# A change to a kernel

A Trainium2 kernel in raw Bass. Each change is traced through the code before it is run; then its result is given, and at the end why.

## The inputs

From the reference program:

~~~python
kernel_name = 'mk_xattn_ffn_d2_seqx_r4_1ad2f1'
~~~

The reference program's inputs, by name, type and shape:

~~~text
x: float32 [32, 256, 256]
ctx_768: float32 [32, 77, 192]
L0_xattn_Wq: float32 [256, 1024]
L0_xattn_Wk: float32 [192, 1024]
L0_xattn_Wv: float32 [192, 1024]
L0_xattn_Wo: float32 [1024, 256]
L0_xattn_bo: float32 [256]
L0_ffn_w_gate: int32 [768, 256]
L0_ffn_w_up: int32 [768, 256]
L0_ffn_w_down: int32 [256, 768]
L1_xattn_Wq: float32 [256, 1024]
L1_xattn_Wk: float32 [192, 1024]
L1_xattn_Wv: float32 [192, 1024]
L1_xattn_Wo: float32 [1024, 256]
L1_xattn_bo: float32 [256]
L1_ffn_rhs: float32 [256, 256]
~~~

## The kernel

This version passes the check below. Parts that the changes do not touch are left out, as marked.

~~~python
from contextlib import ExitStack
import numpy as np
import concourse.bass as bass
from concourse import mybir
ALU = mybir.AluOpType
ACT = mybir.ActivationFunctionType
F32 = mybir.dt.float32
F32R = mybir.dt.float32r
F16 = mybir.dt.float16
I32 = mybir.dt.int32
AX_X = mybir.AxisListType.X
P = 128
HEADS, DH = 16, 64
UNITS = 4
HPU = HEADS // UNITS
PPU = HPU // 2
EPS = 1e-5
INT8_MAX = 127.0
MAGIC = 1.5 * 2.0 ** 23
def xattn_ffn_kernel(nc, x, ctx, wq0, wk0, wv0, wo0, bo0, w_gate, w_up, w_down,
                     wq1, wk1, wv1, wo1, bo1, rhs, out):
    B, NQ, D = x.shape
    NK, DC = ctx.shape[1], ctx.shape[2]
    INNER = HEADS * DH
    HID = w_gate.shape[0]
    QT = NQ // P
    KT = D // P
    MT = INNER // P
    HC = HID // P
# ... lines 30 to 36 left out
    NB = 2 * B
    G_SCALE = 0.5 / INT8_MAX
    W_UP = 64.0
    Q_DOWN, O_DOWN = DH ** -0.5 / W_UP, 1.0 / W_UP
# ... lines 41 to 44 left out
    with stack:
        def sb(name, shape, dt, where=stack):
            return where.enter_context(nc.sbuf_tensor(name, shape, dt))
        def sem(name):
            return stack.enter_context(nc.semaphore(name))
# ... lines 50 to 60 left out
        bo_b = [sb(f"bo_b{l}", [P, D], F32) for l in range(2)]
# ... lines 62 to 67 left out
        x_in, xn = (x_pair[:, i, :].rearrange("p (t d) -> p t d", d=D) for i in range(2))
        st1 = sb("st1", [P, QT, 6], F32)
        mv1 = sb("mv1", [P, QT, 2], F32)
        ve1 = sb("ve1", [P, QT], F32)
        rs1 = sb("rs1", [P, QT], F32)
        psum = stack.enter_context(nc.psum_tensor("psum", [P, 8, 512], F32))
# ... lines 74 to 107 left out
        s_x = sem("s_x")
        s_st, s_mv, s_ve, s_rs, s_xn = (sem(f"s_{a}") for a in ("st", "mv", "ve", "rs", "xn"))
# ... lines 110 to 518 left out
        late_raw = sb("late_raw", [P, len(late_items), INNER], F32)
        x_res = sb("x_res", [P, QT, D], F32)
        xT_h = sb("xT_h", [P, KT, NQ], F16)
# ... lines 522 to 530 stand in the diff
        pr = sb("pr", [P, QT, HPU, NK], F32)
        p16 = [sb(f"p16_{i}", [P, QT, 2, HPU, P], F16) for i in range(2)]
        pT = [sb(f"pT_{i}", [P, 2 * HPU, NQ], F16) for i in range(2)]
        oT_h = sb("oT_h", [P, PPU, NQ], F16)
        oT_l = sb("oT_l", [P, PPU, NQ], F16)
        x1 = sb("x1", [P, QT, D], F32)
        st2 = sb("st2", [P, QT, 6], F32)
        mv2 = sb("mv2", [P, QT, 2], F32)
        rs2 = sb("rs2", [P, QT], F32)
        ve2 = sb("ve2", [P, QT], F32)
        x2 = sb("x2", [P, QT, D], F32)
# ... lines 542 to 546 left out
        hT_h = sb("hT_h", [P, HC, NQ], F16)
        hT_l = sb("hT_l", [P, HC, NQ], F16)
        am = sb("am", [P, QT], F32)
# ... lines 550 to 556 stand in the diff
        y = sb("y", [P, QT, D], F32)
# ... lines 558 to 564 stand in the diff
        s_vb = [sem(f"s_vb{g}") for g in range(2)]
        s_xr = sem("s_xr")
        s_y = sem("s_y")
        s_xt, s_xh, s_xl = sem("s_xt"), sem("s_xh"), sem("s_xl")
        s_q, s_qh, s_ql = sem("s_q"), sem("s_qh"), sem("s_ql")
        s_s, s_m = sem("s_s"), sem("s_m")
        s_e = sem("s_e")
        s_r, s_p = sem("s_r"), sem("s_p")
        s_ph, s_pl = sem("s_ph"), sem("s_pl")
        s_pgo = sem("s_pgo")
        s_pt = [sem(f"s_pt{i}") for i in range(2)]
        s_pv, s_oh, s_ol = sem("s_pv"), sem("s_oh"), sem("s_ol")
# ... lines 577 to 586 stand in the diff
        s_kz = sem("s_kz")
        x_src = [x.rearrange("b (t p) d -> b p t d", p=P), mid_d.rearrange("b (t p) d -> b p t d", p=P)]
        y_dst = [mid_d.rearrange("b (t p) d -> b p t d", p=P), out.rearrange("b (t p) d -> b p t d", p=P)]
        def as_f16(bank):
            return bank[:, 0, :].bitcast(F16).rearrange("p (k q) -> p k q", q=NQ)
        def batch_of(ap, b):
# ... lines 593 to 612 stand in the diff
                    if l2 == 0:
                        out.append(("down", 1))
# ... lines 615 to 624 stand in the diff
                return s_x2l, h
            if kind == "turned_q":
                return s_qe, h - 1 - B
            if kind == "gu":
                return s_hf, HC * (h - 1 if k == 0 else h - 2) + k + 1
# ... lines 630 to 661 stand in the diff
            @block.sync
            def _(sp):
                def load_keys(g, at, l):
                    for a in range(2):
                        sp.dma_start(kb[g][a * DH:(a + 1) * DH, :, :, a * NK:(a + 1) * NK].rearrange(
                            "p r m k -> p (r m) k"),
                            keys_d[l][a * DH:(a + 1) * DH, g, :, bass.ds(at, NK)]).then_inc(s_kb[g], 16)
                def load_values(g, at, l):
# ... lines 670 to 683 stand in the diff
                    return e if isinstance(e, int) else sp.snap(e)
                def load_late():
                    for k, item in enumerate(late_items):
                        d, src = late_raw[:, k, :], item[0]
                        if len(src.shape) == 3:
# ... lines 689 to 697 stand in the diff
                    if l0 is not None:
# ... lines 699 to 713 stand in the diff
                            load_keys(1, at_own, l0)
                            if l1 is not None:
                                sp.wait_ge(s_pv, n - 2)
                            load_values(0, at_own, l0)
                        if l0 is not None and u == 2:
                            if ln is not None:
                                sp.wait_ge(s_s, n + 2)
                                load_keys(0, at_next, ln)
# ... lines 722 to 730 stand in the diff
                            if l1 is not None:
                                sp.wait_ge(s_x1, h)
                            load_x(x_res[:, :, :], s_xr, b_own, l0)
                        if like == 0 and u == 3:
                            load_late()
                        if (u == 3 and l2 == 0) or (u == 2 and l2 == 1):
                            sp.wait_ge(*((s_yd, QT * (h - 1)) if l2 == 0 else (s_yq, h - 1 - B)))
# ... lines 738 to 741 left out
            def _(pe):
                def turn(dst, src):
                    for k in range(KT):
                        for t in range(QT):
                            last = pe.transpose(dst[:, k, t * P:(t + 1) * P], src[:, t, k * P:(k + 1) * P],
                                                (ident if src.dtype == F32 else ident16)[:, :])
                    return last
# ... lines 749 to 761 stand in the diff
                def queries(u, l, o):
                    for a in range(PPU):
                        w = slice((u * PPU + a) * P, (u * PPU + a + 1) * P)
                        terms = [(ww, xx, k) for k in range(KT) for ww, xx in
                                 ((wq_h[l], xT_h), (wq_h[l], xT_l), (wq_l[l], xT_h))]
                        for q, (ww, xx, k) in enumerate(terms):
                            last = pe.matmul(o[:, a, :], ww[:, k, w], xx[:, k, :], start=(q == 0),
                                             stop=(q == len(terms) - 1))
                    last.then_inc(s_q, 1)
# ... lines 771 to 795 left out
                def gate_up(c, o):
                    for a, w in ((0, wgT), (1, wuT)):
                        terms = [(k, xx) for k in range(KT) for xx in (x2T_h, x2T_l)]
                        for q, (k, xx) in enumerate(terms):
                            last = pe.matmul(o[:, a, :], w[:, k, c * P:(c + 1) * P], xx[:, k, :], start=(q == 0),
                                             stop=(q == len(terms) - 1))
                    last.then_inc(s_g, 1)
                def down(t, o):
                    terms = [(c, hh) for c in range(HC) for hh in (hT_h, hT_l)]
                    for q, (c, hh) in enumerate(terms):
                        last = pe.matmul(o[:, 0, :], hh[:, c, t * P:(t + 1) * P], wdT[:, c, :], start=(q == 0),
                                         stop=(q == len(terms) - 1))
                    last.then_inc(s_d, 1)
                def quantised(t, o):
                    for k in range(KT):
                        last = pe.matmul(o[:, 0, :], qiT[:, k, t * P:(t + 1) * P], rhs_q[:, k, :], start=(k == 0),
# ... lines 812 to 826 stand in the diff
                    for u in range(UNITS):
                        two, three = (l0 if u >= d else l1 for d in (2, 3))
# ... lines 829 to 865 stand in the diff
                            pe.wait_ge(s_x2l, h)
                            gate_up(0, bank("gu", 0))
                bodies(pe, body)
            @block.scalar
            def _(act):
# ... lines 871 to 880 stand in the diff
                    def tanh_gate(c, b):
                        act.wait_ge(s_g, HC * b + c + 1)
                        act.activation(th[:, c % 2, :], bank("gu", c)[:, 0, :], ACT.Tanh,
                                       scale=G_SCALE).then_inc(s_th, 1)
                    def high_hidden(c):
                        act.wait_ge(s_hf, HC * (h - 2) + c + 1)
                        high(hT_h[:, c, :], hf[:, c % 2, :]).then_inc(s_hh, 1)
# ... lines 888 to 894 stand in the diff
                        if l0 is not None:
                            if l1 is not None or u >= 2:
                                act.wait_ge(s_p, QT * (n + u - 1))
                            act.wait_ge(s_m, n + u + 1)
# ... lines 899 to 934 stand in the diff
                            act.activation(hi, late_raw[:, u, :], ACT.Copy, scale=scale).then_inc(s_lh, 1)
                bodies(act, body)
            @block.vector
# ... lines 938 to 962 stand in the diff
                    def hidden(c):
                        k = HC * (h - 2) + c
                        o = RG[gu0] if c == 0 else bank("gu", c)
                        dve.wait_ge(s_th, k + 1)
                        dve.scalar_tensor_tensor(out=sg[:, c % 2, :], in0=th[:, c % 2, :], scalar=1.0,
                                                 in1=o[:, 0, :], op0=ALU.add, op1=ALU.mult).then_inc(s_sg, 1)
                        dve.wait_ge(s_sg, k + 1)
                        if c >= 2:
                            dve.wait_ge(s_hl, k - 1)
                        dve.scalar_tensor_tensor(out=hf[:, c % 2, :], in0=o[:, 1, :], scalar=HID_SCALE,
                                                 in1=sg[:, c % 2, :], op0=ALU.mult, op1=ALU.mult).then_inc(s_hf, 1)
                    def out_rows(t):
                        dve.wait_ge(s_d, QT * (h - 2) + t + 1)
                        dve.wait_ge(s_yx, h - 1)
                        dve.scalar_tensor_tensor(out=y[:, t, :], in0=bank("down", t)[:, 0, :], scalar=FFN_SCALE,
                                                 in1=y[:, t, :], op0=ALU.mult, op1=ALU.add).then_inc(s_yd, 1)
                    def descale(t):
                        dve.wait_ge(s_a1, QT * (h - 2 - B) + t + 1)
# ... lines 981 to 1066 stand in the diff
                        if l1 == 0 and u == 3:
                            dve.wait_ge(s_x2h, h)
# ... lines 1069 to 1074 stand in the diff
                            dve.scalar_tensor_tensor(out=lo, in0=late_raw[:, u, :], scalar=scale,
                                                     in1=hi, op0=ALU.mult,
                                                     op1=ALU.subtract).then_inc(s_ll, 1)
                bodies(dve, body)
            @block.gpsimd
            def _(pool):
                for t in kb:
# ... lines 1082 to 1134 stand in the diff
        'L1_xattn_Wo', 'L1_xattn_bo', 'L1_ffn_rhs']
_OUTS = [((32, 256, 256), 'float32')]
def kernel(**inputs):
# ... lines 1138 to 1143 left out
    for name in _INS:
        a = _np.ascontiguousarray(inputs[name])
        arrays[f"in_{name}_dram"] = a
        args.append(nc.dram_tensor(f"in_{name}_dram", a.shape, _mybir.dt.from_np(a.dtype), kind="ExternalInput").ap())
    for i, (shape, dtype) in enumerate(_OUTS):
        dt = _mybir.dt.from_np(_np.dtype(dtype))
        args.append(nc.dram_tensor(f"out_{i}_dram", shape, dt, kind="ExternalOutput").ap())
# ... lines 1151 to 1153 left out
~~~

## The check

Each version is built for the chip and then run in the instruction-level simulator with its race detector on. The run must end, and the outputs must be finite and agree with the reference within bounds. A version can fail by a data race, a semaphore race, a deadlock, NaN or inf, wrong values, a read of memory that it has not written, or a refusal by the build. The simulator fills memory that was never written with NaN and refuses most reads of bytes that still belong to an earlier tile. The race detector takes semaphore waits and drains, with what follows from them, as order. Queue order serves between TensorE's matmuls and transposes, except in the row-tile case below; on another engine it does not order a compute instruction's write after an earlier compute instruction's read, whatever the distance. It also counts as data races, when nothing orders them, two engines on one PSUM bank and 32-partition quadrant, reads included; two matmuls from different row tiles of one tiling mode into one bank and quadrant; and two Pool instructions in which different Q7 cores both read or both write the same 16 partitions, the cores being counted from each operand's start partition. A wait on an engine's compute instruction covers its earlier compute instructions. Most reads of SBUF or PSUM bytes last written under another tensor's name are refused, padding included.

## Change 1, to the kernel above

~~~diff
--- before.py
+++ after.py
@@ -522,9 +522,9 @@
         xT_l = sb("xT_l", [P, KT, NQ], F16)
         kb = [sb(f"kb{g}", [P, 2, HALF, 2 * NK], F16) for g in range(2)]
         vb = [sb(f"vb{g}", [NK, 2, 2 * HPU * DH], F16) for g in range(2)]
-        qT_h = sb("qT_h", [P, PPU, NQ], F16)
-        qT_l = sb("qT_l", [P, PPU, NQ], F16)
-        nmax = sb("nmax", [P, QT, HPU], F32)
+        qT_h = [sb(f"qT_h{i}", [P, PPU, NQ], F16) for i in range(2)]
+        qT_l = [sb(f"qT_l{i}", [P, PPU, NQ], F16) for i in range(2)]
+        nmax = [sb(f"nmax{i}", [P, QT, HPU], F32) for i in range(2)]
         ex = [sb(f"ex{i}", [P, QT, HPU, NK], F32) for i in range(2)]
         den = [sb(f"den{i}", [P, QT, HPU], F32) for i in range(2)]
         rden = [sb(f"rden{i}", [P, QT, HPU], F32) for i in range(2)]
@@ -550,7 +550,6 @@
         lsc = sb("lsc", [P, QT], F32)
         linv = sb("linv", [P, QT], F32)
         q_a = sb("q_a", [P, QT, D], F32)
-        q_b = sb("q_b", [P, QT, D], F32)
         q_i = sb("q_i", [P, QT, D], F16)
         qiT = sb("qiT", [P, KT, NQ], F16)
         ya = sb("ya", [P, QT, D], F32)
@@ -558,7 +557,7 @@
         SC = psum[:, 0:2, 0:HPU * NK]
         OV = psum[:, 4, :].rearrange("p (a q) -> p a q", q=NQ)
         OA = psum[:, 5, :].rearrange("p (t d) -> p t d", d=D)
-        RG = [psum[:, 6 + i, :].rearrange("p (a q) -> p a q", q=NQ) for i in range(2)]
+        RG = [psum[:, i, :].rearrange("p (a q) -> p a q", q=NQ) for i in (6, 7, 2, 3)]
         s_late = sem("s_late")
         s_lh, s_ll = sem("s_lh"), sem("s_ll")
         s_kb = [sem(f"s_kb{g}") for g in range(2)]
@@ -577,10 +576,12 @@
         s_oa = sem("s_oa")
         s_xb, s_x1 = sem("s_xb"), sem("s_x1")
         s_st2, s_mv2, s_ve2, s_rs2, s_x2 = (sem(f"s_{a}") for a in ("st2", "mv2", "ve2", "rs2", "x2"))
+        s_xgo, s_x2go = sem("s_xgo"), sem("s_x2go")
+        s_stgo, s_st2go = sem("s_stgo"), sem("s_st2go")
         s_xt2, s_x2h, s_x2l = sem("s_xt2"), sem("s_x2h"), sem("s_x2l")
         s_g, s_th, s_sg, s_hf, s_hh, s_hl = (sem(f"s_{a}") for a in ("g", "th", "sg", "hf", "hh", "hl"))
         s_d, s_yd = sem("s_d"), sem("s_yd")
-        s_am, s_ls, s_li, s_qa, s_qb, s_qi = (sem(f"s_{a}") for a in ("am", "ls", "li", "qa", "qb", "qi"))
+        s_am, s_ls, s_li, s_qa, s_qi = (sem(f"s_{a}") for a in ("am", "ls", "li", "qa", "qi"))
         s_yx, s_yq = sem("s_yx"), sem("s_yq")
         s_qt, s_qe = sem("s_qt"), sem("s_qe")
         s_a1, s_ya = sem("s_a1"), sem("s_ya")
@@ -593,20 +594,20 @@
             return ap[bass.ds(b, 1)].rearrange("o p t d -> (o p) t d")
         def layer_of(g):
             return None if g < 0 or g >= NB else g // B
-        def uses(l2, l1, l0, ln):
+        def uses(l2, l1, l0, ln, lnn):
             out = []
             for u in range(UNITS):
-                if l0 is not None and (u < UNITS - 1 or ln is not None):
+                if l0 is not None and (u < 2 or ln is not None):
                     out.append(("q", u))
                 if l2 == 0:
-                    out += [[("gu", 1), ("gu", 2)], [("gu", 3), ("gu", 4)], [], [("down", 0)]][u]
+                    out += [[("gu", 1), ("gu", 2)], [("gu", 3)], [("gu", 5)], [("down", 0)]][u]
                 if l2 == 1:
-                    out += [[], [("turned_q", 0), ("down", 0), ("down", 1)], [], []][u]
-                if u == 2:
+                    out += [[("turned_q", 0)], [("down", 0), ("down", 1)], [], []][u]
+                if u == 1:
                     if l0 is not None and ln is not None:
                         out.append(("turned_x", 0))
                     if l2 == 0:
-                        out.append(("gu", 5))
+                        out.append(("gu", 4))
                 if u == 3:
                     if l1 == 0:
                         out.append(("turned_x2", 0))
@@ -615,10 +616,10 @@
                     if l1 == 0:
                         out.append(("gu", 0))
             return out
-        def released(use, h, l2, l1):
+        def released(use, h, l2):
             kind, k = use
             if kind == "q":
-                return s_ql, UNITS * h + k + 2
+                return s_ql, UNITS * h + k + 3
             if kind == "turned_x":
                 return s_xl, h + 2
             if kind == "turned_x2":
@@ -630,32 +631,36 @@
             if l2 == 0:
                 return s_yd, QT * (h - 2) + k + 1
             return s_ya, QT * (h - 2 - B) + k + 1
-        kinds, gu0 = {}, None
-        ring = [(("turned_x", 0), -1), (("q", UNITS - 1), -1)]
-        place = 0
+        kinds, gu0, place = {}, None, 1
+        last_use = [(("q", 2), -1), (("q", 3), -1), (("turned_x", 0), -1), None]
         for h in range(NB + 2):
-            ls = tuple(layer_of(h + d) for d in (-2, -1, 0, 1))
-            plan, here = {}, []
-            for q, use in enumerate(uses(*ls)):
-                before = (ring + here)[-2]
-                plan[use] = ((place + q) % 2, before)
-                here.append((use, 0))
-            place += len(here)
-            ring = [(use, d - 1) for use, d in (ring + here)[-2:]]
+            ls = tuple(layer_of(h + d) for d in (-2, -1, 0, 1, 2))
+            plan = {}
+            for use in uses(*ls):
+                if use[0] == "q":
+                    where = use[1] % 2
+                else:
+                    where = 2 + place % 2
+                    place += 1
+                before = last_use[where]
+                plan[use] = (where, before and (before[0], before[1] - h))
+                last_use[where] = (use, h)
             kinds[h] = (ls, plan, gu0)
             gu0 = plan[("gu", 0)][0] if ("gu", 0) in plan else None
-        for loop in (range(3, B - 1), range(B + 3, NB - 1)):
-            assert all(kinds[h] == kinds[loop[0]] for h in loop)
+        LOOPS = ((3, B - 2), (B + 3, NB - 2))
+        for first, last in LOOPS:
+            assert all(kinds[h] == kinds[first] for h in range(first, last))
         def bodies(eng, body):
             def one(h, like):
                 ls, plan, gu0 = kinds[like]
                 body(h, plan, like, gu0, *ls)
-            for first, last in ((3, B - 1), (B + 3, NB - 1)):
+            for first, last in LOOPS:
                 for h in range(first - 3, first):
                     one(h, h)
                 with eng.Fori(first, last) as h:
                     one(h, first)
                 one(last, last)
+                one(last + 1, last + 1)
             one(NB, NB)
             one(NB + 1, NB + 1)
         with nc.Block() as block:
@@ -670,14 +675,13 @@
                     src = vals_d[l].rearrange("r k c -> k r c")[bass.ds(at, NK), :,
                                                                g * 2 * HPU * DH:(g + 1) * 2 * HPU * DH]
                     sp.dma_start(vb[g][:, :, :], src).then_inc(s_vb[g], 16)
-                def turn_probabilities(n, i, p_free):
-                    for t in range(QT):
-                        if t == 0 and p_free is not None:
-                            sp.wait_ge(s_pv, p_free)
-                        sp.wait_ge(s_pl, QT * n + t + 1)
-                        sp.sem_inc(s_pgo, 1)
-                        sp.dma_start_transpose(pT[i][:, :, t * P:(t + 1) * P],
-                                               p16[i][:, t, :, :, :].rearrange("p r h k -> p (r h k)")).then_inc(s_pt[i], 16)
+                def turn_probabilities(n, i, t, p_free):
+                    if p_free is not None:
+                        sp.wait_ge(s_pv, p_free)
+                    sp.wait_ge(s_pl, QT * n + t + 1)
+                    sp.sem_inc(s_pgo, 1)
+                    sp.dma_start_transpose(pT[i][:, :, t * P:(t + 1) * P],
+                                           p16[i][:, t, :, :, :].rearrange("p r h k -> p (r h k)")).then_inc(s_pt[i], 16)
                 def load_x(dst, s, b, l):
                     sp.dma_start(dst, batch_of(x_src[l], b)).then_inc(s, 16)
                 def ready(e):
@@ -689,9 +693,11 @@
                             d = d.rearrange("p (t d) -> p t d", d=D)
                         sp.dma_start(d, src).then_inc(s_late, 16)
                 sp.sem_inc(s_y, 16)
+                sp.wait_ge(s_xn, QT)
+                load_x(x_in[:, :, :], s_x, 1, 0)
                 sp.wait_ge(s_kz, 4)
                 load_keys(0, 0, 0)
-                def body(h, plan, like, gu0, l2, l1, l0, ln):
+                def body(h, plan, like, gu0, l2, l1, l0, ln, lnn):
                     n = UNITS * h
                     if l2 is not None:
                         b_out = ready(h - 2 - l2 * B)
@@ -699,15 +705,14 @@
                         b_own = ready(h - l0 * B)
                         at_own = ready((h - l0 * B) * NK)
                     if ln is not None:
-                        b_next = ready(h + 1 - ln * B)
                         at_next = ready((h + 1 - ln * B) * NK)
+                    if lnn is not None:
+                        b_far = ready(h + 2 - lnn * B)
                     for u in range(UNITS):
-                        if l0 is not None and ln is not None:
-                            if u == 0:
-                                if ln == 1:
-                                    sp.wait_ge(s_y, 16 * (h + 3 - B))
-                                sp.wait_ge(s_xn, QT * (h + 1))
-                                load_x(x_in[:, :, :], s_x, b_next, ln)
+                        one = l0 if u >= 1 else l1
+                        p_free = n + u - 2 if l1 is not None or u == UNITS - 1 else None
+                        if one is not None:
+                            turn_probabilities(n + u - 1, (u - 1) % 2, 0, p_free)
                         if l0 is not None and u == 0:
                             if l1 is not None:
                                 sp.wait_ge(s_s, n)
@@ -722,9 +727,13 @@
                             if l1 is not None:
                                 sp.wait_ge(s_pv, n)
                             load_values(1, at_own, l0)
-                        if (l0 if u >= 1 else l1) is not None:
-                            turn_probabilities(n + u - 1, (u - 1) % 2,
-                                               n + u - 2 if l1 is not None or u == UNITS - 1 else None)
+                        if one is not None:
+                            turn_probabilities(n + u - 1, (u - 1) % 2, 1, None)
+                        if lnn is not None and u == 1:
+                            if lnn == 1:
+                                sp.wait_ge(s_y, 16 * (h + 4 - B))
+                            sp.wait_ge(s_xn, QT * (h + 2))
+                            load_x(x_in[:, :, :], s_x, b_far, lnn)
                         if u == 3 and l0 is not None:
                             if l0 == 1:
                                 sp.wait_ge(s_y, 16 * (h + 2 - B))
@@ -749,13 +758,14 @@
                 def scores(n, u, k_need):
                     pe.wait_ge(s_ql, n + 1)
                     pe.wait_ge(s_kb[u // 2], k_need)
+                    i = u % 2
                     for t in range(QT):
                         if not (isinstance(n, int) and n == 0):
                             pe.wait_ge(s_e, QT * (n - 1) + t + 1)
                         for a in range(PPU):
                             o = SC[:, t, a * 2 * NK:(a + 1) * 2 * NK]
                             ts = slice(t * P, (t + 1) * P)
-                            for q, (w, part) in enumerate(((qT_h, 0), (qT_h, 1), (qT_l, 0))):
+                            for q, (w, part) in enumerate(((qT_h[i], 0), (qT_h[i], 1), (qT_l[i], 0))):
                                 last = pe.matmul(o, w[:, a, ts], kb[u // 2][:, part, u % 2 * PPU + a, :], start=(q == 0),
                                                  stop=(q == 2))
                     last.then_inc(s_s, 1)
@@ -812,15 +822,18 @@
                                          stop=(k == KT - 1))
                     last.then_inc(s_a1, 1)
                 pe.wait_ge(s_xn, QT)
-                turn(RG[0], xn).then_inc(s_xt, 1)
+                turn(RG[2], xn).then_inc(s_xt, 1)
                 pe.wait_ge(s_xl, 1)
-                queries(0, 0, RG[1])
-                def body(h, plan, like, gu0, l2, l1, l0, ln):
+                queries(0, 0, RG[0])
+                queries(1, 0, RG[1])
+                def body(h, plan, like, gu0, l2, l1, l0, ln, lnn):
                     n = UNITS * h
                     def bank(*use):
-                        where, (before, d) = plan[use]
-                        ls = kinds[like + d][0] if like + d >= 0 else (None, None, None, 0)
-                        pe.wait_ge(*released(before, h + d, ls[0], ls[1]))
+                        where, before = plan[use]
+                        if before is not None:
+                            d = before[1]
+                            l2_then = kinds[like + d][0][0] if like + d >= 0 else None
+                            pe.wait_ge(*released(before[0], h + d, l2_then))
                         return RG[where]
                     if like == B - 1:
                         pe.wait_ge(s_ll, len(late_items))
@@ -829,37 +842,38 @@
                         if l0 is not None:
                             scores(n + u, u, 32 * (h + 1))
                         if ("q", u) in plan:
-                            if u == UNITS - 1:
+                            if u == 2:
                                 pe.wait_ge(s_xl, h + 2)
-                            queries((u + 1) % UNITS, l0 if u < UNITS - 1 else ln, bank("q", u))
+                            queries((u + 2) % UNITS, l0 if u < 2 else ln, bank("q", u))
+                        if l2 == 0 and u == 2:
+                            gate_up(5, bank("gu", 5))
                         if three is not None:
                             if u == 3 and l1 is not None:
                                 pe.wait_ge(s_x1, h)
                             project(n + u - 3, (u - 3) % UNITS, three)
                         if l2 == 0 and u < 2:
-                            gate_up(2 * u + 1, bank("gu", 2 * u + 1))
-                        if ("turned_x", 0) in plan and u == 2:
+                            gate_up((1, 3)[u], bank("gu", (1, 3)[u]))
+                        if ("turned_x", 0) in plan and u == 1:
                             pe.wait_ge(s_xn, QT * (h + 2))
                             turn(bank("turned_x", 0), xn).then_inc(s_xt, 1)
                         if two is not None:
                             weigh_values(n + u - 2, (u - 2) % UNITS, 16 * (h if u < 2 else h + 1),
                                          32 * (2 * h + (u - 2) // 2 + 1))
-                        if l2 == 0 and u == 3:
-                            pe.wait_ge(s_hl, HC * (h - 1))
-                            down(0, bank("down", 0))
-                        if l2 == 1 and u == 1:
+                        if l2 == 0 and u < 2:
+                            gate_up((2, 4)[u], bank("gu", (2, 4)[u]))
+                        if l2 == 1 and u == 0:
                             pe.wait_ge(s_qi, h - 1 - B)
                             turn(as_f16(bank("turned_q", 0)), q_i).then_inc(s_qt, 1)
-                        if l1 == 0 and u == 3:
-                            pe.wait_ge(s_x2, QT * h)
-                            turn(bank("turned_x2", 0), x2).then_inc(s_xt2, 1)
-                        if l2 == 0 and u < 3:
-                            c = (2, 4, 5)[u]
-                            gate_up(c, bank("gu", c))
                         if l2 == 1 and u == 1:
                             pe.wait_ge(s_qe, h - 1 - B)
                             for t in range(QT):
                                 quantised(t, bank("down", t))
+                        if l2 == 0 and u == 3:
+                            pe.wait_ge(s_hl, HC * (h - 1))
+                            down(0, bank("down", 0))
+                        if l1 == 0 and u == 3:
+                            pe.wait_ge(s_x2, QT * h)
+                            turn(bank("turned_x2", 0), x2).then_inc(s_xt2, 1)
                         if l2 == 0 and u == 3:
                             down(1, bank("down", 1))
                         if l1 == 0 and u == 3:
@@ -871,10 +885,11 @@
                 def high(dst, src, scale=1.0):
                     return act.activation(dst, src, ACT.Copy, scale=scale)
                 act.wait_ge(s_xt, 1)
-                high(xT_h[:, :, :], RG[0]).then_inc(s_xh, 1)
-                act.wait_ge(s_q, 1)
-                high(qT_h[:, :, :], RG[1], Q_DOWN).then_inc(s_qh, 1)
-                def body(h, plan, like, gu0, l2, l1, l0, ln):
+                high(xT_h[:, :, :], RG[2]).then_inc(s_xh, 1)
+                for i in range(2):
+                    act.wait_ge(s_q, i + 1)
+                    high(qT_h[i][:, :, :], RG[i], Q_DOWN).then_inc(s_qh, 1)
+                def body(h, plan, like, gu0, l2, l1, l0, ln, lnn):
                     n = UNITS * h
                     def bank(*use):
                         return RG[plan[use][0]]
@@ -888,7 +903,7 @@
                     def exponentials(i, t):
                         for b in range(HPU):
                             last = act.activation(ex[i][:, t, b, :], SC[:, t, b * NK:(b + 1) * NK], ACT.Exp,
-                                                  bias=nmax[:, t, b:b + 1], accum_out=den[i][:, t, b:b + 1])
+                                                  bias=nmax[i][:, t, b:b + 1], accum_out=den[i][:, t, b:b + 1])
                         last.then_inc(s_e, 1)
                     for u in range(UNITS):
                         two = l0 if u >= 2 else l1
@@ -899,36 +914,34 @@
                             exponentials(u % 2, 0)
                         if l2 == 0:
                             high_hidden((0, 2, 4, 5)[u])
-                        if l2 == 1 and u == 1:
-                            act.wait_ge(s_qb, h - 1 - B)
-                            act.activation(q_i[:, :, :], q_b[:, :, :], ACT.Copy, bias=-MAGIC).then_inc(s_qi, 1)
-                        if ("q", u) in plan:
-                            act.wait_ge(s_q, n + u + 2)
-                            high(qT_h[:, :, :], bank("q", u), Q_DOWN).then_inc(s_qh, 1)
+                        if l2 == 0 and u == 2:
+                            tanh_gate(5, h - 2)
+                        if ("turned_x", 0) in plan and u == 1:
+                            act.wait_ge(s_xt, h + 2)
+                            high(xT_h[:, :, :], bank("turned_x", 0)).then_inc(s_xh, 1)
                         if l0 is not None:
                             exponentials(u % 2, 1)
                         if l2 == 0 and u < 2:
-                            tanh_gate(2 * u + 1, h - 2)
-                        if ("turned_x", 0) in plan and u == 2:
-                            act.wait_ge(s_xt, h + 2)
-                            high(xT_h[:, :, :], bank("turned_x", 0)).then_inc(s_xh, 1)
+                            tanh_gate((1, 3)[u], h - 2)
+                        if ("q", u) in plan:
+                            act.wait_ge(s_q, n + u + 3)
+                            high(qT_h[u % 2][:, :, :], bank("q", u), Q_DOWN).then_inc(s_qh, 1)
                         if two is not None:
                             act.wait_ge(s_pv, n + u - 1)
                             high(oT_h[:, :, :], OV).then_inc(s_oh, 1)
+                        if l2 == 0 and u < 2:
+                            high_hidden((1, 3)[u])
+                            tanh_gate((2, 4)[u], h - 2)
                         if l1 == 0 and u == 3:
                             act.wait_ge(s_xt2, h)
                             high(x2T_h[:, :, :], bank("turned_x2", 0)).then_inc(s_x2h, 1)
-                        if l2 == 0 and u < 2:
-                            high_hidden(2 * u + 1)
-                        if l2 == 1 and u == 0:
-                            act.wait_ge(s_li, h - 1 - B)
+                        if l1 == 0 and u == 3:
+                            tanh_gate(0, h - 1)
+                        if l1 == 1 and u == 3:
+                            act.wait_ge(s_li, h - B)
                             for t in range(QT):
                                 act.activation(q_a[:, t, :], x2[:, t, :], ACT.Copy, scale=linv[:, t:t + 1],
                                                bias=MAGIC).then_inc(s_qa, 1)
-                        if l2 == 0 and u < 3:
-                            tanh_gate((2, 4, 5)[u], h - 2)
-                        if l1 == 0 and u == 3:
-                            tanh_gate(0, h - 1)
                         if like == 1:
                             _, hi, lo, scale = late_items[u]
                             act.wait_ge(s_late, 16 * len(late_items))
@@ -938,25 +951,23 @@
             def _(dve):
                 def low(dst, src, hi):
                     return dve.tensor_tensor(dst, src, hi, ALU.subtract)
-                def low_q(src):
-                    return dve.scalar_tensor_tensor(out=qT_l[:, :, :], in0=src, scalar=Q_DOWN, in1=qT_h[:, :, :],
+                def low_q(i, src):
+                    return dve.scalar_tensor_tensor(out=qT_l[i][:, :, :], in0=src, scalar=Q_DOWN, in1=qT_h[i][:, :, :],
                                                     op0=ALU.mult, op1=ALU.subtract)
-                def stats(src, st, s_done):
+                def statistics(src, st, mv, s_st_, s_go, s_mv_, g):
                     for t in range(QT):
-                        dve.bn_stats(st[:, t, :], src[:, t, :]).then_inc(s_done, 1)
-                def aggregate(st, mv, s_done):
+                        dve.bn_stats(st[:, t, :], src[:, t, :]).then_inc(s_st_, 1)
+                    dve.wait_ge(s_st_, QT * (g + 1))
+                    dve.sem_inc(s_go, 1)
                     for t in range(QT):
-                        dve.bn_aggr(mv[:, t, :], st[:, t, :]).then_inc(s_done, 1)
-                def normalise(dst, src, mv, rs, s_rs_, s_done, g):
-                    dve.wait_ge(s_rs_, g + 1)
-                    for t in range(QT):
-                        dve.tensor_scalar(dst[:, t, :], src[:, t, :], mv[:, t, 0:1], rs[:, t:t + 1],
-                                          ALU.subtract, ALU.mult).then_inc(s_done, 1)
+                        dve.bn_aggr(mv[:, t, :], st[:, t, :]).then_inc(s_mv_, 1)
                 dve.wait_ge(s_xh, 1)
-                low(xT_l[:, :, :], RG[0], xT_h[:, :, :]).then_inc(s_xl, 1)
+                low(xT_l[:, :, :], RG[2], xT_h[:, :, :]).then_inc(s_xl, 1)
                 dve.wait_ge(s_qh, 1)
-                low_q(RG[1]).then_inc(s_ql, 1)
-                def body(h, plan, like, gu0, l2, l1, l0, ln):
+                low_q(0, RG[0]).then_inc(s_ql, 1)
+                dve.wait_ge(s_x, 32)
+                statistics(x_in, st1, mv1, s_st, s_stgo, s_mv, 1)
+                def body(h, plan, like, gu0, l2, l1, l0, ln, lnn):
                     n = UNITS * h
                     def bank(*use):
                         return RG[plan[use][0]]
@@ -981,86 +992,73 @@
                         dve.scalar_tensor_tensor(out=ya[:, t, :], in0=bank("down", t)[:, 0, :],
                                                  scalar=lsc[:, t:t + 1], in1=rhs_sb[:, :], op0=ALU.mult,
                                                  op1=ALU.mult).then_inc(s_ya, 1)
+                    def high_probabilities(u, t):
+                        i = u % 2
+                        dve.wait_ge(s_e, QT * (n + u) + t + 1)
+                        dve.reciprocal(rden[i][:, t, :], den[i][:, t, :]).then_inc(s_r, 1)
+                        if l1 is not None or u >= 2:
+                            dve.wait_ge(s_pt[i], 32 * (2 * h + (u - 2) // 2 + 1))
+                        dve.wait_ge(s_r, QT * (n + u) + t + 1)
+                        r = rden[i][:, t, :].unsqueeze(2).to_broadcast([P, HPU, NK])
+                        dve.tensor_tensor(p16[i][:, t, 0, :, 0:NK], ex[i][:, t, :, :], r, ALU.mult).then_inc(s_ph, 1)
                     for u in range(UNITS):
-                        one, two = (l0 if u >= d else l1 for d in (1, 2))
+                        three = l0 if u >= 3 else l1
                         if l0 is not None:
                             dve.wait_ge(s_s, n + u + 1)
-                            dve.tensor_reduce(nmax[:, :, :], SC.rearrange("p t (h k) -> p t h k", k=NK), AX_X,
+                            dve.tensor_reduce(nmax[u % 2][:, :, :], SC.rearrange("p t (h k) -> p t h k", k=NK), AX_X,
                                               ALU.max, negate=True).then_inc(s_m, 1)
-                        if one is not None:
-                            if l1 is not None or u == UNITS - 1:
-                                dve.wait_ge(s_pt[(u - 1) % 2], 32 * (2 * h + (u - 3) // 2 + 1))
-                            for t in range(QT):
-                                dve.wait_ge(s_p, QT * (n + u - 1) + t + 1)
-                                dve.tensor_copy(p16[(u - 1) % 2][:, t, 0, :, 0:NK], pr[:, t, :, :]).then_inc(s_ph, 1)
+                        if three is not None:
+                            dve.wait_ge(s_oh, n + u - 2)
+                            low(oT_l[:, :, :], OV, oT_h[:, :, :]).then_inc(s_ol, 1)
                         if l2 == 0:
                             hidden((0, 2, 4, 5)[u])
-                        if l0 is not None and ln is not None and u == 2:
-                            normalise(xn, x_in, mv1, rs1, s_rs, s_xn, h + 1)
-                        if l2 == 1 and u == 1:
-                            dve.wait_ge(s_qa, QT * (h - 1 - B))
-                            dve.tensor_scalar(q_b[:, :, :], q_a[:, :, :], MAGIC - INT8_MAX, MAGIC + INT8_MAX,
-                                              ALU.max, ALU.min).then_inc(s_qb, 1)
-                        if l0 is not None and ln is not None and u == 1:
-                            dve.wait_ge(s_x, 16 * (h + 2))
-                            stats(x_in, st1, s_st)
-                            dve.wait_ge(s_st, QT * (h + 2))
-                        if l2 == 1 and u == 0:
-                            normalise(x2, x1, mv2, rs2, s_rs2, s_x2, h - 2)
-                        if l1 == 1 and u == 3:
-                            dve.wait_ge(s_x1, h)
-                            stats(x1, st2, s_st2)
-                            dve.wait_ge(s_st2, QT * h)
-                        if l1 == 0 and u == 3:
-                            normalise(x2, x1, mv2, rs2, s_rs2, s_x2, h - 1)
+                        if l0 is not None and (u < 3 or ln is not None):
+                            dve.wait_ge(s_qh, n + u + 2)
+                            low_q((u + 1) % 2, RG[(u + 1) % 2]).then_inc(s_ql, 1)
                         if l2 == 1 and u == 1:
                             dve.wait_ge(s_qt, h - 1 - B)
-                            dve.tensor_copy(qiT[:, :, :], as_f16(bank("turned_q", 0))).then_inc(s_qe, 1)
-                        if ("q", u) in plan:
-                            dve.wait_ge(s_qh, n + u + 2)
-                            low_q(bank("q", u)).then_inc(s_ql, 1)
-                        if l1 == 1 and u == 3:
-                            aggregate(st2, mv2, s_mv2)
-                        if l0 is not None and ln is not None and u == 1:
-                            aggregate(st1, mv1, s_mv)
+                            dve.tensor_scalar(qiT[:, :, :], as_f16(bank("turned_q", 0)), -INT8_MAX, None,
+                                              ALU.max).then_inc(s_qe, 1)
+                        if l0 is not None:
+                            high_probabilities(u, 0)
+                        if ("turned_x", 0) in plan and u == 1:
+                            dve.wait_ge(s_xh, h + 2)
+                            low(xT_l[:, :, :], bank("turned_x", 0), xT_h[:, :, :]).then_inc(s_xl, 1)
+                        if l2 == 0 and u < 2:
+                            hidden((1, 3)[u])
                         if l2 == 1 and u == 0:
-                            g = h - 2 - B
-                            dve.wait_ge(s_x2, QT * (h - 1))
-                            dve.tensor_reduce(am[:, :], x2[:, :, :], AX_X, ALU.max,
-                                              apply_absolute_value=True).then_inc(s_am, 1)
-                            dve.wait_ge(s_am, g + 1)
-                            dve.tensor_scalar(lsc[:, :], am[:, :], 1e-12, 1.0 / INT8_MAX, ALU.max,
-                                              ALU.mult).then_inc(s_ls, 1)
-                            dve.wait_ge(s_ls, g + 1)
-                            dve.reciprocal(linv[:, :], lsc[:, :]).then_inc(s_li, 1)
-                        if l0 is not None:
-                            dve.wait_ge(s_e, QT * (n + u + 1))
-                            dve.reciprocal(rden[u % 2][:, :, :], den[u % 2][:, :, :]).then_inc(s_r, 1)
-                        if l2 == 0 and u < 2:
-                            hidden(2 * u + 1)
+                            dve.wait_ge(s_qa, QT * (h - 1 - B))
+                            dve.tensor_scalar(q_i[:, :, :], q_a[:, :, :], MAGIC + INT8_MAX, MAGIC,
+                                              ALU.min, ALU.subtract).then_inc(s_qi, 1)
                         if l1 is not None and u == 2:
                             dve.wait_ge(s_oa, h)
                             dve.wait_ge(s_xb, h)
+                            if like != 1:
+                                dve.wait_ge(s_x2, QT * (h - 1))
                             if l2 == 0:
                                 dve.wait_ge(s_yx, h - 1)
                             elif l2 == 1:
                                 dve.wait_ge(s_yq, h - 1 - B)
                             dve.scalar_tensor_tensor(out=x1[:, :, :], in0=OA, scalar=O_DOWN, in1=x_res[:, :, :],
                                                      op0=ALU.mult, op1=ALU.add).then_inc(s_x1, 1)
+                        if l1 == 1 and u == 3:
+                            g = h - 1 - B
+                            dve.wait_ge(s_x2, QT * h)
+                            dve.tensor_reduce(am[:, :], x2[:, :, :], AX_X, ALU.max,
+                                              apply_absolute_value=True).then_inc(s_am, 1)
                         if l2 == 0 and u == 3:
                             out_rows(0)
-                        if ("turned_x", 0) in plan and u == 2:
-                            dve.wait_ge(s_xh, h + 2)
-                            low(xT_l[:, :, :], bank("turned_x", 0), xT_h[:, :, :]).then_inc(s_xl, 1)
-                        if l1 == 0 and u == 2:
+                        if l0 is not None:
+                            high_probabilities(u, 1)
+                        if l1 == 1 and u == 3:
+                            dve.wait_ge(s_am, g + 1)
+                            dve.tensor_scalar(lsc[:, :], am[:, :], 1e-12, 1.0 / INT8_MAX, ALU.max,
+                                              ALU.mult).then_inc(s_ls, 1)
+                            dve.wait_ge(s_ls, g + 1)
+                            dve.reciprocal(linv[:, :], lsc[:, :]).then_inc(s_li, 1)
+                        if l1 is not None and u == 2:
                             dve.wait_ge(s_x1, h)
-                            stats(x1, st2, s_st2)
-                            dve.wait_ge(s_st2, QT * h)
-                        if two is not None:
-                            dve.wait_ge(s_oh, n + u - 1)
-                            low(oT_l[:, :, :], OV, oT_h[:, :, :]).then_inc(s_ol, 1)
-                        if l1 == 0 and u == 2:
-                            aggregate(st2, mv2, s_mv2)
+                            statistics(x1, st2, mv2, s_st2, s_st2go, s_mv2, h - 1)
                         if l2 == 1 and u == 1:
                             for t in range(QT):
                                 descale(t)
@@ -1069,6 +1067,9 @@
                             low(x2T_l[:, :, :], bank("turned_x2", 0), x2T_h[:, :, :]).then_inc(s_x2l, 1)
                         if l2 == 0 and u == 3:
                             out_rows(1)
+                        if lnn is not None and u == 3:
+                            dve.wait_ge(s_x, 16 * (h + 3))
+                            statistics(x_in, st1, mv1, s_st, s_stgo, s_mv, h + 2)
                         if like == 2:
                             _, hi, lo, scale = late_items[u]
                             dve.wait_ge(s_lh, u + 1)
@@ -1082,53 +1083,62 @@
                     pool.memset(t[:, :, :, :], 0.0).then_inc(s_kz, 1)
                 for t in p16:
                     pool.memset(t[:, :, :, :, :], 0.0).then_inc(s_kz, 1)
-                def inverse_deviation(mv, ve, rs, s_mv_, s_ve_, s_rs_, g):
+                def normalise(dst, src, mv, ve, rs, s_mv_, s_ve_, s_rs_, s_done, s_go, g):
                     pool.wait_ge(s_mv_, QT * (g + 1))
                     pool.tensor_tensor(ve[:, :], mv[:, :, 1], eps[:, :], ALU.add).then_inc(s_ve_, 1)
                     pool.wait_ge(s_ve_, g + 1)
                     pool.tensor_tensor(rs[:, :], ve[:, :], half_neg[:, :], ALU.pow).then_inc(s_rs_, 1)
-                def body(h, plan, like, gu0, l2, l1, l0, ln):
+                    pool.wait_ge(s_rs_, g + 1)
+                    pool.sem_inc(s_go, 1)
+                    for t in range(QT):
+                        pool.tensor_scalar(dst[:, t, :], src[:, t, :], mv[:, t, 0:1], rs[:, t:t + 1],
+                                           ALU.subtract, ALU.mult).then_inc(s_done, 1)
+                def body(h, plan, like, gu0, l2, l1, l0, ln, lnn):
                     n = UNITS * h
                     def low_hidden(c):
                         pool.wait_ge(s_hh, HC * (h - 2) + c + 1)
                         pool.tensor_tensor(hT_l[:, c, :], hf[:, c % 2, :], hT_h[:, c, :],
                                            ALU.subtract).then_inc(s_hl, 1)
+                    def low_probabilities(u, t):
+                        i = u % 2
+                        pool.wait_ge(s_r, QT * (n + u) + t + 1)
+                        r = rden[i][:, t, :].unsqueeze(2).to_broadcast([P, HPU, NK])
+                        pool.tensor_tensor(pr[:, t, :, :], ex[i][:, t, :, :], r, ALU.mult).then_inc(s_p, 1)
+                        pool.wait_ge(s_p, QT * (n + u) + t + 1)
+                        pool.wait_ge(s_ph, QT * (n + u) + t + 1)
+                        pool.tensor_tensor(p16[i][:, t, 1, :, 0:NK], pr[:, t, :, :], p16[i][:, t, 0, :, 0:NK],
+                                           ALU.subtract).then_inc(s_pl, 1)
                     for u in range(UNITS):
-                        if (l0 if u >= 1 else l1) is not None:
-                            for t in range(QT):
-                                pool.wait_ge(s_ph, QT * (n + u - 1) + t + 1)
-                                d = p16[(u - 1) % 2]
-                                pool.tensor_tensor(d[:, t, 1, :, 0:NK], pr[:, t, :, :], d[:, t, 0, :, 0:NK],
-                                                   ALU.subtract).then_inc(s_pl, 1)
-                        if l1 == 0 and u == 3:
-                            inverse_deviation(mv2, ve2, rs2, s_mv2, s_ve2, s_rs2, h - 1)
-                        if l2 == 0:
-                            low_hidden((0, 2, 4, 5)[u])
+                        if u == 0 and l0 is not None and ln is not None:
+                            pool.wait_ge(s_xt, h + 1)
+                            normalise(xn, x_in, mv1, ve1, rs1, s_mv, s_ve, s_rs, s_xn, s_xgo, h + 1)
+                        if u == 0 and l1 is not None:
+                            pool.wait_ge(s_xr, 16 * h)
+                            bias = bo_b[l1][:, :].unsqueeze(1).to_broadcast([P, QT, D])
+                            pool.tensor_tensor(x_res[:, :, :], x_res[:, :, :], bias, ALU.add).then_inc(s_xb, 1)
+                        if l1 is not None and u == 3:
+                            if l1 == 0 or like == B + 1:
+                                if like != 1:
+                                    pool.wait_ge(s_xt2, h - 1)
+                            else:
+                                pool.wait_ge(s_qa, QT * (h - 1 - B))
+                            normalise(x2, x1, mv2, ve2, rs2, s_mv2, s_ve2, s_rs2, s_x2, s_x2go, h - 1)
                         if l2 == 1 and u == 2:
                             pool.wait_ge(s_y, 16 * (h - 1))
                             pool.wait_ge(s_ya, QT * (h - 1 - B))
                             pool.tensor_tensor(y[:, :, :], ya[:, :, :], x1[:, :, :], ALU.add).then_inc(s_yq, 1)
-                        if l1 == 1 and u == 3:
-                            inverse_deviation(mv2, ve2, rs2, s_mv2, s_ve2, s_rs2, h - 1)
+                        if l2 == 0:
+                            low_hidden((0, 2, 4, 5)[u])
                         if l0 is not None:
-                            pool.wait_ge(s_r, n + u + 1)
-                            if not (isinstance(n, int) and n + u == 0):
-                                pool.wait_ge(s_pl, QT * (n + u))
-                            for t in range(QT):
-                                r = rden[u % 2][:, t, :].unsqueeze(2).to_broadcast([P, HPU, NK])
-                                pool.tensor_tensor(pr[:, t, :, :], ex[u % 2][:, t, :, :], r, ALU.mult).then_inc(s_p, 1)
-                        if u == 1 and l0 is not None and ln is not None:
-                            inverse_deviation(mv1, ve1, rs1, s_mv, s_ve, s_rs, h + 1)
-                        if u == 0 and l1 is not None:
-                            pool.wait_ge(s_xr, 16 * h)
-                            bias = bo_b[l1][:, :].unsqueeze(1).to_broadcast([P, QT, D])
-                            pool.tensor_tensor(x_res[:, :, :], x_res[:, :, :], bias, ALU.add).then_inc(s_xb, 1)
+                            low_probabilities(u, 0)
                         if l2 == 0 and u == 1:
                             pool.wait_ge(s_y, 16 * (h - 1))
                         if l2 == 0 and u < 2:
-                            low_hidden(2 * u + 1)
+                            low_hidden((1, 3)[u])
                         if l2 == 0 and u == 1:
                             pool.tensor_copy(y[:, :, :], x1[:, :, :]).then_inc(s_yx, 1)
+                        if l0 is not None:
+                            low_probabilities(u, 1)
                 bodies(pool, body)
 _INS = ['x', 'ctx_768', 'L0_xattn_Wq', 'L0_xattn_Wk', 'L0_xattn_Wv', 'L0_xattn_Wo', 'L0_xattn_bo',
         'L0_ffn_w_gate', 'L0_ffn_w_up', 'L0_ffn_w_down', 'L1_xattn_Wq', 'L1_xattn_Wk', 'L1_xattn_Wv',
~~~

### Trace

1. Hunks in order.
 - qT_h, qT_l and nmax become pairs, and q_b goes.
 - RG grows to four views over PSUM banks 6, 7, 2, 3.
 - New semaphores s_xgo, s_x2go, s_stgo and s_st2go appear; s_qb goes.
 - `uses` and `released` are rewritten, with query slots fixed by `use[1] % 2` and the rest alternating over slots 2 and 3.
 - Fixed loops become (3, B-2) and (B+3, NB-2).
 - SP splits the probability transposes by t and loads x two batches ahead.
 - PE runs queries two units ahead and moves the gates, turned_x, turned_q and quantised.
 - ACT, DVE and Pool are reordered; normalise moves to Pool, and pr is now written and read only on Pool.

2. Shapes: the output is (32, 256, 256), so B = 32, NB = 64, QT = 2. With ls = layers of h-2, h-1, h, h+1, h+2, the loops cover h = 3..29 and 35..61. At h = 29 lnn is layer_of(31) = 0, and at h = 61 it is layer_of(63) = 1, so ls is constant in each loop.

3. Does the build assertion on `kinds` hold? Non-query uses in a full layer-0 body: gu1, gu2, gu3, turned_x, gu4, gu5, down0, turned_x2, down1, gu0, which is 10, even. In a full layer-1 body: turned_q, down0, down1, turned_x, which is 4, even. Parity therefore repeats, and `before[1] - h` makes distances relative. h = 2 and h = 34 already have full use lists, so h = 3 and h = 35 match their successors. The assertion passes.

4. Query slots. Unit u makes query n+u+2 into RG[u % 2]. The former holder is query n+u, and `s_ql, UNITS * h + k + 3` with k = u-2 gives s_ql >= n+u+1. At h = 0: u = 0 has before ("q", 2), -1, giving -4+2+3 = 1; u = 1 gives 2. scores(n+u) already needs the same count. ACT overwrites qT_h[u % 2] after s_q >= n+u+3, an increment that follows scores n+u on PE, and that in turn waited for low_q of query n+u. DVE overwrites qT_l[(u+1) % 2] after s_s >= n+u+1, past scores n+u-1. Ordered. At h = 63, ln is None: queries stop after u = 1 and low_q after u = 2, so the counts agree.

5. Pool pr, where the old wait on s_pl went away. Is the write of pr[:, t] ordered after the previous unit's subtract? For t = 0, the earlier unit's `pool.wait_ge(s_p, ...)` for t = 1 covers the mult of t = 1 and everything before it, including the t = 0 subtract. For t = 1, the wait on this unit's t = 0 mult covers the previous t = 1 subtract. Closed by those waits.

6. ex and rden. ACT rewrites ex[i] after s_p >= QT*(n+u-1), so Pool has read unit n+u-2, and after s_m >= n+u+1, a DVE instruction later than DVE's read. rden is rewritten after s_e, which inherits both. p16[i] is rewritten on DVE after s_pt[i] counts both transposes of the earlier use, and Pool's half follows s_ph. Ordered.

7. x_in, st1, mv1: SP reloads after s_xn QT*(h+2). DVE's statistics(h+2) waits for s_x 16*(h+3), so it sits behind Pool's normalise, which sits behind the former bn_aggr. The first trips: the preamble load makes s_x 32, and g = 1 statistics wait for exactly 32. x1 at u = 2 waits for s_x2 QT*(h-1), and for s_yx h-1 (l2 == 0) or s_yq h-1-B (l2 == 1), so mv2 and x1 are free of their former Pool readers.

8. Non-query slots, layer 0, order of `uses` against the order on PE. u = 0: gu1, gu2; PE issues gate_up(1), then gate_up(2). u = 1: gu3, turned_x, gu4; PE issues gate_up(3), turn, then gate_up(4). u = 2: gu5. u = 3: down0, turned_x2, down1, gu0, the same on PE. turned_x takes the slot of gu2, released by s_hf of hidden(2), which DVE issues before its low of xT at u = 1. gu4 takes the slot of gu3, released by hidden(3); ACT reaches tanh 3 after turned_x's copy. No cycle in layer 0.

9. The same comparison for layer 1. `uses` at u = 0 gives turned_q. At u = 1 the line `[[("turned_q", 0)], [("down", 0), ("down", 1)], [], []][u]` comes first, and `out.append(("turned_x", 0))` after it. List: turned_q, down0, down1, turned_x. With slots p, p+1, p, p+1 modulo 2, turned_x shares down0's slot and its `before` is (("down", 0), 0), the same h.

10. What does PE issue at u = 1 with l2 == 1? After scores, queries and project comes `if ("turned_x", 0) in plan and u == 1:` with `turn(bank("turned_x", 0), xn)`. Then weigh_values, and only later `if l2 == 1 and u == 1:` with `quantised(t, bank("down", t))`. The issue order is turned_x, down0, down1, contrary to the plan.

11. Is such a body reached? l2 == 1 starts at h = B+2 = 34; there l0 = 1 and ln = layer_of(35) = 1, so turned_x is in the plan. bank("turned_x", 0) has d = 0 and l2_then = kinds[34][0][0] = 1, and `released` falls through to `return s_ya, QT * (h - 2 - B) + k + 1`, which is s_ya >= 1 at h = 34.

12. Who raises s_ya? Only DVE's descale in the printed lines, `.then_inc(s_ya, 1)`, at l2 == 1 and u == 1. The first such body is h = 34. descale(0) waits for `s_a1, QT * (h - 2 - B) + t + 1` = 1. s_a1 is raised by quantised(0) on PE, which stands behind the PE wait of step 11. Is there an earlier increment of either? Layer-0 bodies use s_yd and s_d, so both counts are 0. PE waits for DVE, and DVE waits for a PE instruction behind that wait.

13. Independently, DVE at h = 34, u = 1 also waits for s_xh h+2 before its low of xT, which needs the very turn that is blocked. The cycle does not depend on timing.

14. Remaining places. ACT's q_a reads x2 and linv after s_li, and x2 is rewritten after s_qa; DVE's q_i takes min then subtract, and the lower clamp moved to qiT, with legal PSUM input and SBUF output. Whether banks 2 and 3 carry setup data is in lines left out.

15. Weighing: the printed layer-0 accesses traced are ordered, and the build assertions hold. The plan's order at u = 1 of layer-1 bodies disagrees with PE's order, and the wait it yields can never be met. The forecast is a hang at h = 34, on every schedule.

Verdict before the run: it deadlocks (chance of passing: 3 in 100).

### Result

The version deadlocked.

~~~text
DeadlockException: Deadlock detected!
simulate(): machine quiescent with 27 timeline(s) still parked — deadlock:
  core 0 I-2377: parked on SemWait { wait: SyncWait { sync_type: semaphore, id: 166, ant_name: Some("s_pv"), wait_mode: sem_ge_imm, wait_value: Some(136), wait_reg: None }, receive_overhead_ns: 0 }
  core 0 I-5222: parked on SemWait { wait: SyncWait { sync_type: semaphore, id: 202, ant_name: Some("s_ya"), wait_mode: sem_ge_imm, wait_value: Some(1), wait_reg: None }, receive_overhead_ns: 29 }
  core 0 I-6969: parked on SemWait { wait: SyncWait { sync_type: semaphore, id: 150, ant_name: Some("s_xt"), wait_mode: sem_ge_imm, wait_value: Some(36), wait_reg: None }, receive_overhead_ns: 8 }
[cut]
~~~

## Trying a fix

Steps 9 to 12 found this: PE's I-5222 waits for s_ya >= 1, DVE's first descale. ACT's s_xt 36 and SP's s_pv 136 are h = 34's followers; the rest is cut. Listing turned_x before down matches PE; moving quantised instead would leave low of xT ahead of descale on DVE.

~~~diff
--- before.py
+++ after.py
@@ -602,6 +602,6 @@
                 if l2 == 0:
                     out += [[("gu", 1), ("gu", 2)], [("gu", 3)], [("gu", 5)], [("down", 0)]][u]
-                if l2 == 1:
-                    out += [[("turned_q", 0)], [("down", 0), ("down", 1)], [], []][u]
+                if l2 == 1 and u == 0:
+                    out.append(("turned_q", 0))
                 if u == 1:
                     if l0 is not None and ln is not None:
@@ -609,4 +609,6 @@
                     if l2 == 0:
                         out.append(("gu", 4))
+                    if l2 == 1:
+                        out += [("down", 0), ("down", 1)]
                 if u == 3:
                     if l1 == 0:
~~~

The layer-1 list becomes turned_q, turned_x, down0, down1, as PE issues them. turned_x then waits for the previous body's down1, down0 for this body's s_qe, and down1 for s_xl h+2, which DVE raises before descale. The number of uses is unchanged, so the loop assertion still holds. Layer-0 lists are untouched. The remaining risk is a second fault in layer-1 bodies or the tail that the hang hid; the counts recounted there agree. Chance of passing: 85 in 100.

The patched version passed the check.

The run confirms the reordered list through both layers and the tail; the patched version was not run on a chip. It cures the fault. In bodies with turned_x, `quantised(1)` now waits for the low half of x, since its bank held turned_x before. What was said above of the downs' waits fails from h = 63, where `ln is not None` is false: down 0 then follows the previous body's down 1, and down 1 follows turned_q.

## Why change 1 failed

The deciding rule is in the code: a wait must not depend on an instruction behind it on its own queue. `bank` takes each wait from the slot's former holder in `uses`, so the uses that share a slot have to stand in that list in PE's issue order. Before the change turned_x stood at u = 2, in the list and on PE alike, after both downs at u = 1. A chip would hang too, by the code (not run), since PE's instructions wait on the same semaphores.

The trace in hindsight. The forecast was right. Steps 9 to 12 decided it, and they hold: the order of `uses`, the order on PE and the count that PE waits for. Step 13's DVE wait for s_xh is consistent with ACT's parked wait, since that count is raised after the blocked turn.

Step 14 left open whether banks 2 and 3 carry setup data, in lines left out. The patched version keeps those banks and passed, so the check found no conflict there. The hang hid no second fault that the check could find.

To carry over. When slots are planned from a list of uses and each wait comes from the former holder, compare, slot by slot, the list's order with the engine's issue order for every kind of body, the second layer's included.
